# A change to a kernel

A Trainium2 kernel in raw Bass. Each change is traced through the code before it is run; then its result is given, and at the end why.

## The inputs

The reference program's inputs, by name, type and shape:

~~~text
x: float32 [2, 512, 128]
itok_B_6_14: int32 [2]
condB_theta: float32 [2]
condB_phi: float32 [2]
L0_cond_ln_g: float32 [128]
L0_cond_ln_b: float32 [128]
L0_cond_subj_emb: float32 [32, 64]
L0_cond_hyp_w1: float32 [64, 128]
L0_cond_hyp_b1: float32 [128]
L0_cond_hyp_w2: float32 [128, 128]
L0_cond_hyp_b2: float32 [128]
L0_cond_sty_w1: float32 [128, 64]
L0_cond_sty_b1: float32 [64]
L0_cond_sty_w2: float32 [64, 256]
L0_cond_sty_b2: float32 [256]
L0_cond_router_w: float32 [128, 8]
L0_cond_exp_w1: float32 [8, 128, 512]
L0_cond_exp_b1: float32 [8, 512]
L0_cond_exp_w2: float32 [8, 512, 128]
L0_cond_exp_b2: float32 [8, 128]
~~~

## The kernel

This version passes the check below. Parts that the changes do not touch are left out, as marked.

~~~python
import math
from contextlib import ExitStack
import concourse.bass as bass
from concourse import mybir
ALU = mybir.AluOpType
ACT = mybir.ActivationFunctionType
AX_X = mybir.AxisListType.X
F32 = mybir.dt.float32
F32R = mybir.dt.float32r
I32 = mybir.dt.int32
P = 128
B = 2
T = 512
TT = T // P
E = 8
FF = 512
FC = FF // P
S = 32
SE = 64
SH = 128
UE = B * FC
UP = 2 * UE
GP = 2 * B
PAIRS = E // 2
# ... lines 25 to 28 left out
NT = 2
# ... lines 30 to 37 left out
LN_EPS = 1e-5
TIME_EPS = 1e-8
GAMMA_EPS = 1e-8
# ... lines 41 to 49 stand in the diff
            return ctx.enter_context(nc.sbuf_tensor(name, shape, dtype))
        def sem(name):
            return ctx.enter_context(nc.semaphore(name))
        x_tok = sb("x_tok", [P, B * TT, P])
        xn_tok = sb("xn_tok", [P, B * TT, P])
        w_raw = sb("w_raw", [P, E, 2 * FF])
        w_hi = [sb(f"w_hi{i}", [P, 2 * FF], F32R) for i in range(2)]
        w_lo = [sb(f"w_lo{i}", [P, 2 * FF], F32R) for i in range(2)]
        b1_now = [sb(f"b1_now{i}", [P, FC]) for i in range(2)]
        h_all = sb("h_all", [P, B, T])
        h_hi = sb("h_hi", [P, B, T], F32R)
        h_lo = sb("h_lo", [P, B, T], F32R)
        hid = [sb(f"hid{i}", [P, T]) for i in range(NR)]
        hid_hi = [sb(f"hid_hi{i}", [P, T], F32R) for i in range(NZ)]
        hid_lo = [sb(f"hid_lo{i}", [P, T], F32R) for i in range(NZ)]
        weighted = [sb(f"weighted{i}", [P, T]) for i in range(NT)]
# ... lines 66 to 85 stand in the diff
        emb_t = sb("emb_t", [SE, B])
        hyp_1 = sb("hyp_1", [SH, B])
        hyp_2 = sb("hyp_2", [SH, B])
        sty_1 = sb("sty_1", [SH // 2, B])
        gamma = sb("gamma", [P, B])
        beta = sb("beta", [P, B])
        soft = sb("soft", [P, 4 * B])
# ... lines 93 to 101 stand in the diff
        part_odd = sb("part_odd", [P, 1], I32)
        rank_i = sb("rank_i", [P, B * TT, E], I32)
        rank = sb("rank", [P, B * TT, E])
# ... lines 105 to 109 left out
        rot = sb("rot", [P, B, P])
        rot_t = sb("rot_t", [P, B, P])
        r3 = [P, B * TT, E]
# ... lines 113 to 121 left out
        red = sb("red", [P, 10, B * TT])
        combine_t = sb("combine_t", [E, B * T])
        combine_dram = nc.dram_tensor("combine_dram", (E, B * T), F32, kind="Internal").ap()
# ... lines 125 to 145 stand in the diff
        w_rest_loaded = sem("w_rest_loaded")
        combine_stored = sem("combine_stored")
        cb_first_loaded = sem("cb_first_loaded")
        cb_second_loaded = sem("cb_second_loaded")
        cb_rest_loaded = sem("cb_rest_loaded")
        out_stored = sem("out_stored")
        consts_ready = sem("consts_ready")
        onehot_step = sem("onehot_step")
# ... lines 154 to 168 stand in the diff
        h_ready = sem("h_ready")
        h_hi_ready = sem("h_hi_ready")
        h_lo_ready = sem("h_lo_ready")
# ... lines 172 to 180 left out
        dve_step = sem("dve_step")
# ... lines 182 to 191 left out
        final_ready = sem("final_ready")
        out_by_act = sem("out_by_act")
        out_by_dve = sem("out_by_dve")
        b1_copied = sem("b1_copied")
        block = ctx.enter_context(nc.Block())
# ... lines 197 to 210 stand in the diff
            for e in range(E):
                loaded = cb_first_loaded if e == 0 else cb_second_loaded if e == 1 else cb_rest_loaded
# ... lines 213 to 243 stand in the diff
            nc.gpsimd.iota(rank_i[:, :, :], [[0, B * TT], [-1, E]], base=E, channel_multiplier=0)\
                .then_inc(consts_ready, 1)
            for m in (above, below):
                nc.gpsimd.memset(m[:, :], 0.0).then_inc(consts_ready, 1)
            for n, (m, base) in enumerate(((above, 1), (below, -1))):
                pool.wait_ge(consts_ready, 6 + n)
                nc.gpsimd.affine_select(out=m[:, :], in_=m[:, :], compare_op=ALU.not_equal, fill=1.0,
                                        base=base, pattern=[[-1, P]], channel_multiplier=1)\
                    .then_inc(consts_ready, 1)
            def split_low(i, k):
                for half in range(2):
                    cols = slice(half * FF, (half + 1) * FF)
                    pool.wait_ge(w_hi_ready, 4 * i + 2 * k + half + 1)
# ... lines 257 to 267 stand in the diff
                    .then_inc(y_added, 1)
            def pair(i, first=False, last=False):
# ... lines 270 to 277 stand in the diff
            split_low(0, 0)
            pair(0, first=True)
            with pool.Fori(1, PAIRS - 1) as i:
                pair(i)
            pair(PAIRS - 1, last=True)
# ... lines 283 to 333 stand in the diff
                    nc.scalar.copy(b1_now[k % 2][:, :], b1_cols[:, bass.ds((2 * i + k) * FC, FC)])\
                        .then_inc(b1_copied, 1)
                nc.scalar.activation(w_hi[k % 2][:, cols], w_raw[:, 2 * i + k, cols], ACT.Copy)\
                    .then_inc(w_hi_ready, 1)
            def hidden(i, k, first):
                u = UP * i + k
                bias = b1_now[k // UE][:, k % FC:k % FC + 1]
                act.wait_ge(z_ready, u + 1)
                if k % 2 == 0:
                    if not (first and k < NZ):
                        act.wait_ge(unit_done, u - NZ + 1)
                    nc.scalar.activation(hid_hi[k % NZ][:, :], z_ps[k % NZ][:, :], ACT.Relu, bias=bias)\
                        .then_inc(hi_by_act, 1)
                if not (first and k < NR):
# ... lines 348 to 368 stand in the diff
            def combine_columns():
                for b in range(B):
                    act.wait_ge(combine_t_ps, b + 1)
                    nc.scalar.copy(combine_t[:, b * T:(b + 1) * T], combine_ps[b][0:E, :])\
# ... lines 373 to 378 left out
            def pair(i, first=False, last=False):
                for k in range(UP):
                    if k % UE == 0:
                        act.wait_ge(b1_copied, 2 * i + k // UE + 1)
                    hidden(i, k, first)
                    if first and k in extra:
                        extra[k]()
                    half = k % UE - SPLIT_AT
# ... lines 387 to 407 stand in the diff
            def step(ins):
                done[0] += 1
                ins.then_inc(dve_step, 1)
                return done[0]
            def settle(ins):
                dve.wait_ge(dve_step, step(ins))
            def token_stats(b):
# ... lines 415 to 458 stand in the diff
                nc.vector.tensor_copy(h_hi[:, b, :], h_all[:, b, :]).then_inc(h_hi_ready, 1)
# ... lines 460 to 484 stand in the diff
            def reduce(m, src, op):
                settle(nc.vector.tensor_reduce(red[:, m, :], src[:, :, :], axis=AX_X, op=op))
            def tt(o, a, b_, op):
                settle(nc.vector.tensor_tensor(o[:, :, :], a[:, :, :], b_, op))
            def first_at(m, src, mask):
                reduce(m, src, ALU.max)
                tt(pick, src, over(m), ALU.is_equal)
                tt(pick, pick, rank[:, :, :], ALU.mult)
                reduce(m + 1, pick, ALU.max)
                tt(mask, rank, over(m + 1), ALU.is_equal)
            def route_a():
                dve.wait_ge(consts_ready, 5)
                settle(nc.vector.tensor_copy(rank[:, :, :], rank_i[:, :, :]))
                dve.wait_ge(logits_ready, B)
                settle(nc.vector.tensor_reduce(red[:, 0, :], logits_ps[:, 0:B * TT * E].rearrange("p (j e) -> p j e", e=E), axis=AX_X, op=ALU.max))
                nc.vector.tensor_tensor(shifted[:, :, :], logits_ps[:, 0:B * TT * E].rearrange("p (j e) -> p j e", e=E), over(0), ALU.subtract)\
                    .then_inc(shifted_ready, 1)
            def route_b():
                dve.wait_ge(e_prob_ready, 1)
                reduce(1, e_prob, ALU.add)
                settle(nc.vector.reciprocal(red[:, 2, :], red[:, 1, :]))
                tt(prob, e_prob, over(2), ALU.mult)
                first_at(3, prob, mask1)
            def route_c():
                settle(nc.vector.scalar_tensor_tensor(rest[:, :, :], mask1[:, :, :], -2.0, prob[:, :, :],
                                                      ALU.mult, ALU.add))
                first_at(5, rest, mask2)
                tt(mask1, mask1, mask2[:, :, :], ALU.add)
                tt(gates, prob, mask1[:, :, :], ALU.mult)
                reduce(7, gates, ALU.add)
                settle(nc.vector.reciprocal(red[:, 8, :], red[:, 7, :]))
                nc.vector.tensor_tensor(combine[:, :, :], gates[:, :, :], over(8), ALU.mult)\
                    .then_inc(combine_ready, 1)
            def sine_arguments():
                dve.wait_ge(angles_loaded, 32)
                dve.wait_ge(consts_ready, 4)
                settle(nc.vector.tensor_scalar(part[:, 1:2], part[:, 0:1], 2, None, ALU.bitwise_and))
                settle(nc.vector.tensor_scalar(part_odd[:, :], part[:, 0:1], 1, None, ALU.bitwise_and))
                settle(nc.vector.tensor_scalar(part_f[:, 1:2], part[:, 1:2], 0.5, None, ALU.mult))
                settle(nc.vector.tensor_scalar(part_f[:, 2:3], part_f[:, 1:2], -1.0, 1.0, ALU.mult, ALU.add))
                settle(nc.vector.tensor_copy(part_f[:, 3:4], part_odd[:, :]))
                settle(nc.vector.tensor_scalar(ang[:, 0, :], angles[:, 0, :], part_f[:, 2:3], None, ALU.mult))
                settle(nc.vector.scalar_tensor_tensor(ang[:, 1, :], angles[:, 1, :], part_f[:, 1:2], ang[:, 0, :],
                                                      ALU.mult, ALU.add))
                settle(nc.vector.tensor_scalar(ang[:, 2, :], ang[:, 1, :], 1 / (2 * math.pi), ROUND,
                                               ALU.mult, ALU.add))
# ... lines 531 to 541 left out
            def rotations():
                dve.wait_ge(sines_ready, 1)
                dve.wait_ge(consts_ready, 9)
                settle(nc.vector.tensor_scalar(ang[:, 0, :], ang[:, 6, :], part_f[:, 3:4], None, ALU.mult))
                settle(nc.vector.tensor_tensor(ang[:, 1, :], ang[:, 0, :], ang[:, 6, :], ALU.subtract))
                for b in range(B):
                    settle(nc.vector.tensor_scalar(rot_t[:, b, :], ident[:, :], ang[:, 7, b:b + 1], None, ALU.mult))
                for b in range(B):
                    settle(nc.vector.scalar_tensor_tensor(rot[:, b, :], below[:, :], ang[:, 0, b:b + 1],
                                                          rot_t[:, b, :], ALU.mult, ALU.add))
                for b in range(B):
                    settle(nc.vector.scalar_tensor_tensor(rot_t[:, b, :], above[:, :], ang[:, 1, b:b + 1],
                                                          rot[:, b, :], ALU.mult, ALU.add))
                for b in range(B):
                    nc.vector.tensor_copy(rot[:, b, :], rot_t[:, b, :]).then_inc(rot_ready, 1)
            extra = {LOGITS_AT: route_a, EXP_AT: route_b, EXP_AT + 1: route_c, SINE_ARGUMENTS_AT: sine_arguments,
                     SINES_AT + 1: rotations}
            def split_unit(i, k, first):
                dve.wait_ge(hid_ready, UP * i + k + 1)
                if not (first and k < NZ):
# ... lines 562 to 565 left out
                nc.vector.tensor_tensor(hid_lo[k % NZ][:, :], hid[k % NR][:, :],
                                        hid_hi[k % NZ][:, :].bitcast(F32), ALU.subtract).then_inc(lo_ready, 1)
            def weigh_group(i, q, first=False):
                b, e = q % B, 2 * i + q // B
                dve.wait_ge(unit_done, UP * i + (q + 1) * FC)
                if not (first and q < NT):
                    dve.wait_ge(y_added, GP * i + q - NT + 1)
                nc.vector.scalar_tensor_tensor(weighted[q % NT][:, :], o_ps[q % NO][:, :],
                                               b2_cols[:, bass.ds(e, 1)],
                                               combine_all[:, e, b * T:(b + 1) * T], ALU.add, ALU.mult)\
                    .then_inc(weighted_ready, 1)
            first_weighed = {FIRST_WEIGH_AT: 0, FIRST_WEIGH_AT + 1: 1, UP - FC + WEIGH_AT: 2}
            for k in range(UP):
                split_unit(0, k, first=True)
                if k in extra:
                    extra[k]()
                if k in first_weighed:
# ... lines 583 to 587 left out
                    weigh_group(0, q, first=True)
            dve.wait_ge(cb_rest_loaded, (E - 2) * 16)
            with dve.Fori(1, PAIRS) as i:
                for k in range(UP):
                    split_unit(i, k, first=False)
                    if k % FC == WEIGH_AT:
# ... lines 594 to 601 stand in the diff
                return nc.tensor.matmul(o, l, r, start=start, stop=stop)
# ... lines 603 to 635 stand in the diff
                    pe.wait_ge(w_lo_ready, 4 * i + 2 * parity + 1)
                if not (first and k < NZ):
# ... lines 638 to 645 stand in the diff
                    pe.wait_ge(h_hi_ready, b + 1)
                mm(z, w_hi[parity][:, cols], h_hi[:, b, :], True, False)
                mm(z, w_lo[parity][:, cols], h_hi[:, b, :], False, False)
                if first and k in (0, FC):
                    pe.wait_ge(h_lo_ready, b + 1)
                mm(z, w_hi[parity][:, cols], h_lo[:, b, :], False, True).then_inc(z_ready, 1)
            def second_product(i, k, first=False):
                parity, c = k // UE % 2, k % FC
                if k % UE == 0:
                    pe.wait_ge(w_lo_ready, 4 * i + 2 * parity + 2)
                if c == 0:
                    if not first:
                        pe.wait_ge(weighted_ready, GP * i + k // FC - NO + 1)
                    elif k >= 2 * FC:
                        pe.wait_ge(combine_t_ready, k // FC - 1)
                o = o_ps[k // FC % NO][:, :]
                cols = slice(FF + c * P, FF + (c + 1) * P)
                pe.wait_ge(hi_by_act if k % 2 == 0 else hi_by_dve, UP // 2 * i + k // 2 + 1)
                mm(o, w_hi[parity][:, cols], hid_hi[k % NZ][:, :], c == 0, False)
                mm(o, w_lo[parity][:, cols], hid_hi[k % NZ][:, :], False, False)
                pe.wait_ge(lo_ready, UP * i + k + 1)
# ... lines 667 to 682 stand in the diff
                    m.then_inc(combine_t_ps, 1)
            for k in range(UP):
                first_product(0, k, first=True)
                if k in (FC - 2, FC):
                    logits(k // FC)
                if k >= LEAD:
                    second_product(0, k - LEAD, first=True)
                if k == COMBINE_T_AT - 1:
                    combine_transposes()
            with pe.Fori(1, PAIRS) as i:
                for k in range(UP):
                    first_product(i, k, first=False)
                    second_product(i, k - LEAD)
            for k in range(-LEAD, 0):
                second_product(PAIRS, k)
# ... lines 698 to 728 stand in the diff
~~~

## The check

Each version is built for the chip and then run in the instruction-level simulator with its race detector on. The run must end, and the outputs must be finite and agree with the reference within bounds. A version can fail by a data race, a semaphore race, a deadlock, NaN or inf, wrong values, a read of memory that it has not written, or a refusal by the build. The simulator fills memory that was never written with NaN and refuses most reads of bytes that still belong to an earlier tile. The race detector takes semaphore waits and drains, with what follows from them, as order. Queue order serves between TensorE's matmuls and transposes, except in the row-tile case below; on another engine it does not order a compute instruction's write after an earlier compute instruction's read, whatever the distance. It also counts as data races, when nothing orders them, two engines on one PSUM bank and 32-partition quadrant, reads included; two matmuls from different row tiles of one tiling mode into one bank and quadrant; and two Pool instructions in which different Q7 cores both read or both write the same 16 partitions, the cores being counted from each operand's start partition. A wait on an engine's compute instruction covers its earlier compute instructions. Most reads of SBUF or PSUM bytes last written under another tensor's name are refused, padding included.

## Change 1, to the kernel above

~~~diff
--- before.py
+++ after.py
@@ -41,9 +41,16 @@
 ROUND = 1.5 * 2.0 ** 23
 TWO_PI_HIGH = 6.28125
 TWO_PI_LOW = 2 * math.pi - TWO_PI_HIGH
-def conditioned_experts_kernel(nc, x, subject_ids, theta, phi, ln_g, ln_b, subj_emb, hyp_w1, hyp_b1,
-                               hyp_w2, hyp_b2, sty_w1, sty_b1, sty_w2, sty_b2, router_w, exp_w1,
-                               exp_b1, exp_w2, exp_b2, out):
+PACK = {}
+for _name, _rows, _cols in (
+        ("subj_emb", S, SE), ("hyp_w1", SE, SH), ("hyp_b1", SH, 1), ("hyp_b2", SH, 1), ("ln_g", P, 1), ("ln_b", P, 1),
+        ("sty_b1", SH // 2, 1), ("sty_b2", P, 2), ("router_w", P, E), ("exp_b1", P, E * FC), ("exp_b2", P, E),
+        ("hyp_w2", SH, SH), ("sty_w1", SH, SH // 2), ("sty_w2", SH // 2, 2 * P)):
+    _start = max((s + c for _, s, c in PACK.values()), default=0)
+    PACK[_name] = (_rows, _start, _cols)
+PACK_FIRST = PACK["hyp_w2"][1]
+PACK_COLS = max(s + c for _, s, c in PACK.values())
+def conditioned_experts_kernel(nc, x_tokens, x_features, subject_ids, theta, phi, params, exp_w, out):
     ctx = ExitStack()
     with ctx:
         def sb(name, shape, dtype=F32):
@@ -66,20 +73,13 @@
         y_sum = sb("y_sum", [P, B, T])
         combine_all = sb("combine_all", [P, E, B * T])
         out_tok = sb("out_tok", [P, B, T])
-        exp_b_rows = sb("exp_b_rows", [E * FC + E, P])
-        exp_b_cols = sb("exp_b_cols", [P, E * FC + E])
-        b1_cols = exp_b_cols[:, 0:E * FC]
-        b2_cols = exp_b_cols[:, E * FC:E * FC + E]
-        ln_cols = sb("ln_cols", [P, 2])
-        hyp_b_cols = sb("hyp_b_cols", [P, 2])
-        sty_b1_col = sb("sty_b1_col", [SE, 1])
-        sty_b2_cols = sb("sty_b2_cols", [P, 2])
-        emb = sb("emb", [S, SE])
-        hyp_w1_s = sb("hyp_w1_s", [SE, SH])
-        hyp_w2_s = sb("hyp_w2_s", [SH, SH])
-        sty_w1_s = sb("sty_w1_s", [SH, SH // 2])
-        sty_w2_s = sb("sty_w2_s", [SH // 2, 2 * P])
-        router_s = sb("router_s", [P, E])
+        packed = sb("packed", [P, PACK_COLS])
+        def param(name):
+            rows, start, cols = PACK[name]
+            return packed[0:rows, start:start + cols]
+        b1_cols = param("exp_b1")
+        b2_cols = param("exp_b2")
+        ln_g, ln_b = param("ln_g"), param("ln_b")
         ids = sb("ids", [S, B], I32)
         ids_f = sb("ids_f", [S, B])
         onehot = sb("onehot", [S, B])
@@ -93,9 +93,11 @@
         stats = sb("stats", [P, B * TT, 6])
         mean_var = sb("mean_var", [P, B * TT, 2])
         tok_s = sb("tok_s", [P, B, 8, TT])
+        VAR, LN, SEED, SQUARE, HALF_VAR, SQUARE_VAR, RSTD, SHIFT = range(8)
         t_stats = sb("t_stats", [P, B, 6])
         t_mv = sb("t_mv", [P, B, 2])
-        t_s = sb("t_s", [P, B, 16])
+        t_s = sb("t_s", [P, B, 10])
+        MEAN, SHIFTED, SCALE, BIAS = 3, 7, 8, 9
         g_cols = sb("g_cols", [P, 6])
         part = sb("part", [P, 2], I32)
         part_f = sb("part_f", [P, 4])
@@ -125,21 +127,16 @@
         z_ps = [ctx.enter_context(nc.psum_tensor(f"z_ps{i}", [P, T], F32)) for i in range(NZ)]
         o_ps = [ctx.enter_context(nc.psum_tensor(f"o_ps{i}", [P, T], F32)) for i in range(NO)]
         xn_t = [o_ps[0], o_ps[1]]
-        x_t = [o_ps[2], o_ps[3]]
         small_ps = z_ps[2]
-        bias_ps = z_ps[3]
         logits_ps = o_ps[2]
         combine_ps = [o_ps[2], o_ps[3]]
-        final_ps = [[o_ps[0], o_ps[1]], [z_ps[0], z_ps[1]]]
+        final_ps = [o_ps[0], z_ps[0]]
+        final_rest_ps = [o_ps[1], z_ps[1]]
         x_loaded = [sem(f"x_loaded{b}") for b in range(B)]
         subject_loaded = sem("subject_loaded")
-        hyp1_loaded = sem("hyp1_loaded")
-        hyp2_loaded = sem("hyp2_loaded")
-        sty_w_loaded = sem("sty_w_loaded")
-        sty_b_loaded = sem("sty_b_loaded")
-        ln_loaded = sem("ln_loaded")
-        exp_b_loaded = sem("exp_b_loaded")
-        router_loaded = sem("router_loaded")
+        params_loaded = sem("params_loaded")
+        params2_loaded = sem("params2_loaded")
+        y_init = sem("y_init")
         angles_loaded = sem("angles_loaded")
         w_first_loaded = sem("w_first_loaded")
         w_second_loaded = sem("w_second_loaded")
@@ -154,15 +151,13 @@
         subject_mm = sem("subject_mm")
         subject_act = sem("subject_act")
         soft_step = sem("soft_step")
-        bias_t = sem("bias_t")
-        bias_ready = sem("bias_ready")
         style_ready = sem("style_ready")
         tok_var = sem("tok_var")
         tok_seed = sem("tok_seed")
-        xn_ready = sem("xn_ready")
+        tok_rstd = sem("tok_rstd")
+        xn_by_dve = sem("xn_by_dve")
+        xn_by_act = sem("xn_by_act")
         xn_t_ready = sem("xn_t_ready")
-        x_t_ready = sem("x_t_ready")
-        y_init = sem("y_init")
         t_var = sem("t_var")
         t_seed = sem("t_seed")
         affine_ready = sem("affine_ready")
@@ -197,14 +192,21 @@
         HALF = T // 2
         @block.sync
         def _(sp):
-            for b in range(B):
-                sp.dma_start(x_tok[:, b * TT:(b + 1) * TT, :],
-                             x[b].rearrange("(p t) d -> p t d", t=TT)).then_inc(x_loaded[b], 16)
-            for e in range(E):
-                loaded = w_first_loaded if e == 0 else w_second_loaded if e == 1 else w_rest_loaded
-                sp.dma_start(w_raw[:, e, 0:FF], exp_w1[e]).then_inc(loaded, 16)
-                sp.dma_start(w_raw[:, e, FF:2 * FF].rearrange("p (c d) -> p c d", c=FC),
-                             exp_w2[e].rearrange("(c p) d -> p c d", p=P)).then_inc(loaded, 16)
+            def load_x(b):
+                sp.dma_start(x_tok[:, b * TT:(b + 1) * TT, :], x_tokens[:, b]).then_inc(x_loaded[b], 16)
+            def load_w(e, loaded):
+                sp.dma_start(w_raw[:, e, :], exp_w[e]).then_inc(loaded, 16)
+            load_x(0)
+            sp.dma_start(ids[:, :], subject_ids.rearrange("(o b) -> o b", o=1).to_broadcast([S, B]))\
+                .then_inc(subject_loaded, 16)
+            sp.dma_start(packed[:, 0:PACK_FIRST], params[:, 0:PACK_FIRST]).then_inc(params_loaded, 16)
+            load_x(1)
+            sp.dma_start(packed[:, PACK_FIRST:], params[:, PACK_FIRST:]).then_inc(params2_loaded, 16)
+            load_w(0, w_first_loaded)
+            load_w(1, w_second_loaded)
+            sp.dma_start(y_sum[:, :, :], x_features).then_inc(y_init, 16)
+            for e in range(2, E):
+                load_w(e, w_rest_loaded)
             sp.wait_ge(combine_t_ready, B)
             sp.dma_start(combine_dram, combine_t[:, :]).then_inc(combine_stored, 16)
             sp.wait_ge(combine_stored, 16)
@@ -213,31 +215,24 @@
                 sp.dma_start(combine_all[:, e, :],
                              combine_dram[e:e + 1, :].to_broadcast([P, B * T])).then_inc(loaded, 16)
             for b in range(B):
-                out_b = out[b].rearrange("(p t) d -> p (t d)", t=TT)
                 sp.wait_ge(out_by_act, b + 1)
-                sp.dma_start(out_b[:, 0:HALF], out_tok[:, b, 0:HALF]).then_inc(out_stored, 16)
+                sp.dma_start(out[:, b, 0:HALF], out_tok[:, b, 0:HALF]).then_inc(out_stored, 16)
             sp.wait_ge(out_stored, 2 * B * 16)
         @block.gpsimd
         def _(pool):
-            pool.dma_start(sty_w1_s[:, :], sty_w1).then_inc(sty_w_loaded, 16)
-            pool.dma_start(sty_w2_s[:, :], sty_w2).then_inc(sty_w_loaded, 16)
             nc.gpsimd.iota(part[:, 0:1], [[0, 1]], base=0, channel_multiplier=1).then_inc(consts_ready, 1)
             nc.gpsimd.memset(ident[:, :], 0.0).then_inc(consts_ready, 1)
             pool.wait_ge(consts_ready, 2)
             nc.gpsimd.affine_select(out=ident[:, :], in_=ident[:, :], compare_op=ALU.not_equal, fill=1.0,
                                     base=0, pattern=[[-1, P]], channel_multiplier=1).then_inc(consts_ready, 1)
             nc.gpsimd.tensor_copy(part_f[:, 0:1], part[:, 0:1]).then_inc(consts_ready, 1)
-            pool.wait_ge(subject_loaded, 32)
+            pool.wait_ge(subject_loaded, 16)
             nc.gpsimd.tensor_scalar(ids_f[:, :], ids[:, :], float(S - 1), 0.0, ALU.min, ALU.max)\
                 .then_inc(onehot_step, 1)
             pool.wait_ge(onehot_step, 1)
             pool.wait_ge(consts_ready, 4)
             nc.gpsimd.tensor_scalar(onehot[:, :], ids_f[:, :], part_f[0:S, 0:1], None, ALU.is_equal)\
                 .then_inc(onehot_step, 1)
-            pool.dma_start(exp_b_rows[0:E * FC, :], exp_b1.rearrange("e (c p) -> (e c) p", p=P))\
-                .then_inc(exp_b_loaded, 16)
-            pool.dma_start(exp_b_rows[E * FC:E * FC + E, :], exp_b2).then_inc(exp_b_loaded, 16)
-            pool.dma_start(router_s[:, :], router_w).then_inc(router_loaded, 16)
             for n, a in enumerate((theta, phi)):
                 pool.dma_start(angles[:, n, :], a.rearrange("(o b) -> o b", o=1).to_broadcast([P, B]))\
                     .then_inc(angles_loaded, 16)
@@ -257,11 +252,11 @@
                     nc.gpsimd.tensor_tensor(w_lo[k % 2][:, cols], w_raw[:, 2 * i + k, cols],
                                             w_hi[k % 2][:, cols].bitcast(F32), ALU.subtract)\
                         .then_inc(w_lo_ready, 1)
-            def add_group(i, q):
+            def add_group(i, q, first=False):
                 pool.wait_ge(weighted_ready, GP * i + q + 1)
                 b = q % B
-                if isinstance(i, int) and GP * i + q < B:
-                    pool.wait_ge(y_init, b + 1)
+                if first:
+                    pool.wait_ge(y_init, 16)
                 else:
                     pool.wait_ge(y_added, GP * i + q - B + 1)
                 nc.gpsimd.tensor_tensor(y_sum[:, b, :], y_sum[:, b, :], weighted[q % NT][:, :], ALU.add)\
@@ -270,8 +265,8 @@
                 if not first:
                     add_group(i, -1)
                 split_low(i, 1)
-                add_group(i, 0)
-                add_group(i, 1)
+                add_group(i, 0, first)
+                add_group(i, 1, first)
                 if not last:
                     split_low(i, 2)
                     add_group(i, 2)
@@ -283,51 +278,53 @@
         @block.scalar
         def _(act):
             nc.scalar.preload_act_table_set("natural_log_exp_and_others")
-            act.dma_start(ids[:, :], subject_ids.rearrange("(o b) -> o b", o=1).to_broadcast([S, B]))\
-                .then_inc(subject_loaded, 16)
-            act.dma_start(emb[:, :], subj_emb).then_inc(subject_loaded, 16)
-            act.dma_start(hyp_w1_s[:, :], hyp_w1).then_inc(hyp1_loaded, 16)
-            act.dma_start(hyp_b_cols[:, 0:1], hyp_b1.rearrange("(p o) -> p o", o=1)).then_inc(hyp1_loaded, 16)
-            act.dma_start(hyp_w2_s[:, :], hyp_w2).then_inc(hyp2_loaded, 16)
-            act.dma_start(hyp_b_cols[:, 1:2], hyp_b2.rearrange("(p o) -> p o", o=1)).then_inc(hyp2_loaded, 16)
-            act.dma_start(ln_cols[:, 0:1], ln_g.rearrange("(p o) -> p o", o=1)).then_inc(ln_loaded, 16)
-            act.dma_start(ln_cols[:, 1:2], ln_b.rearrange("(p o) -> p o", o=1)).then_inc(ln_loaded, 16)
-            act.dma_start(sty_b1_col[:, :], sty_b1.rearrange("(p o) -> p o", o=1)).then_inc(sty_b_loaded, 16)
-            for n in range(2):
-                act.dma_start(sty_b2_cols[:, n:n + 1], sty_b2[n * P:(n + 1) * P].rearrange("(p o) -> p o", o=1))\
-                    .then_inc(sty_b_loaded, 16)
             def seed(b):
                 act.wait_ge(tok_var, b + 1)
-                nc.scalar.activation(tok_s[:, b, 1, :], tok_s[:, b, 0, :], ACT.Ln).then_inc(tok_seed, 1)
+                nc.scalar.activation(tok_s[:, b, LN, :], tok_s[:, b, VAR, :], ACT.Ln).then_inc(tok_seed, 1)
                 act.wait_ge(tok_seed, 2 * b + 1)
-                nc.scalar.activation(tok_s[:, b, 2, :], tok_s[:, b, 1, :], ACT.Exp, scale=-0.5)\
+                nc.scalar.activation(tok_s[:, b, SEED, :], tok_s[:, b, LN, :], ACT.Exp, scale=-0.5)\
                     .then_inc(tok_seed, 1)
+            def normalise_half(b):
+                act.wait_ge(tok_rstd, 2 * (b + 1))
+                for t in range(TT // 2, TT):
+                    nc.scalar.activation(xn_tok[:, b * TT + t, :], x_tok[:, b * TT + t, :], ACT.Identity,
+                                         scale=tok_s[:, b, RSTD, t:t + 1], bias=tok_s[:, b, SHIFT, t:t + 1])\
+                        .then_inc(xn_by_act, 1)
+            def time_seed(b):
+                act.wait_ge(t_var, b + 1)
+                nc.scalar.activation(t_s[:, b, LN:LN + 1], t_s[:, b, VAR:VAR + 1], ACT.Ln).then_inc(t_seed, 1)
+                act.wait_ge(t_seed, 2 * b + 1)
+                nc.scalar.activation(t_s[:, b, SEED:SEED + 1], t_s[:, b, LN:LN + 1], ACT.Exp, scale=-0.5)\
+                    .then_inc(t_seed, 1)
+            def h_float(b):
+                act.wait_ge(affine_ready, 2 * (b + 1))
+                nc.scalar.activation(h_all[:, b, :], xn_t[b][:, :], ACT.Identity,
+                                     scale=t_s[:, b, SCALE:SCALE + 1], bias=t_s[:, b, BIAS:BIAS + 1])\
+                    .then_inc(h_ready, 1)
             act.wait_ge(subject_mm, 1)
             nc.scalar.copy(emb_t[:, :], small_ps[0:SE, 0:B]).then_inc(subject_act, 1)
+            act.wait_ge(subject_mm, 2)
+            nc.scalar.activation(hyp_1[:, :], small_ps[:, 2:2 + B], ACT.Relu, bias=param("hyp_b1"))\
+                .then_inc(subject_act, 1)
             seed(0)
-            act.wait_ge(subject_mm, 2)
-            nc.scalar.activation(hyp_1[:, :], small_ps[:, 2:2 + B], ACT.Relu, bias=hyp_b_cols[:, 0:1])\
+            act.wait_ge(subject_mm, 3)
+            nc.scalar.activation(hyp_2[:, :], small_ps[:, 4:4 + B], ACT.Identity, bias=param("hyp_b2"))\
+                .then_inc(subject_act, 1)
+            normalise_half(0)
+            act.wait_ge(subject_mm, 4)
+            nc.scalar.activation(sty_1[:, :], small_ps[0:SH // 2, 6:6 + B], ACT.Relu, bias=param("sty_b1"))\
                 .then_inc(subject_act, 1)
             seed(1)
-            act.wait_ge(subject_mm, 3)
-            nc.scalar.activation(hyp_2[:, :], small_ps[:, 4:4 + B], ACT.Identity, bias=hyp_b_cols[:, 1:2])\
-                .then_inc(subject_act, 1)
-            act.wait_ge(subject_mm, 4)
-            act.wait_ge(sty_b_loaded, 48)
-            nc.scalar.activation(sty_1[:, :], small_ps[0:SH // 2, 6:6 + B], ACT.Relu, bias=sty_b1_col[:, :])\
-                .then_inc(subject_act, 1)
             act.wait_ge(subject_mm, 5)
             graw, braw = small_ps[:, 8:8 + B], small_ps[:, 10:10 + B]
-            bias = sty_b2_cols[:, 0:1]
-            nc.scalar.activation(soft[:, 0:B], graw, ACT.Abs, bias=bias).then_inc(soft_step, 1)
-            nc.scalar.activation(soft[:, 3 * B:4 * B], graw, ACT.Relu, bias=bias).then_inc(soft_step, 1)
+            gamma_b, beta_b = param("sty_b2")[:, 0:1], param("sty_b2")[:, 1:2]
+            nc.scalar.activation(soft[:, 0:B], graw, ACT.Abs, bias=gamma_b).then_inc(soft_step, 1)
+            nc.scalar.activation(soft[:, 3 * B:4 * B], graw, ACT.Relu, bias=gamma_b).then_inc(soft_step, 1)
             act.wait_ge(soft_step, 1)
             nc.scalar.activation(soft[:, B:2 * B], soft[:, 0:B], ACT.Exp, scale=-1.0).then_inc(soft_step, 1)
+            nc.scalar.activation(beta[:, :], braw, ACT.Identity, bias=beta_b).then_inc(soft_step, 1)
             act.wait_ge(soft_step, 3)
             nc.scalar.activation(soft[:, 2 * B:3 * B], soft[:, B:2 * B], ACT.Ln, bias=1.0).then_inc(soft_step, 1)
-            nc.scalar.activation(beta[:, :], braw, ACT.Identity, bias=sty_b2_cols[:, 1:2]).then_inc(soft_step, 1)
-            act.wait_ge(bias_t, 1)
-            nc.scalar.copy(exp_b_cols[:, :], bias_ps[:, 0:E * FC + E]).then_inc(bias_ready, 1)
             def split_high(i, k, half):
                 cols = slice(half * FF, (half + 1) * FF)
                 if half == 0:
@@ -348,21 +345,14 @@
                     act.wait_ge(lo_ready, u - NR + 1)
                 nc.scalar.activation(hid[k % NR][:, :], z_ps[k % NZ][:, :], ACT.Relu, bias=bias)\
                     .then_inc(hid_ready, 1)
-            act.wait_ge(w_first_loaded, 32)
-            act.wait_ge(bias_ready, 1)
-            for b in range(B):
-                split_high(0, 0, b)
-                act.wait_ge(t_var, b + 1)
-                nc.scalar.activation(t_s[:, b, 1:2], t_s[:, b, 0:1], ACT.Ln).then_inc(t_seed, 1)
-                act.wait_ge(t_seed, 2 * b + 1)
-                nc.scalar.activation(t_s[:, b, 2:3], t_s[:, b, 1:2], ACT.Exp, scale=-0.5).then_inc(t_seed, 1)
-            for b in range(B):
-                act.wait_ge(affine_ready, 2 * (b + 1))
-                nc.scalar.activation(h_all[:, b, :], xn_t[b][:, :], ACT.Identity, scale=t_s[:, b, 8:9],
-                                     bias=t_s[:, b, 10:11]).then_inc(h_ready, 1)
-            for b in range(B):
-                act.wait_ge(x_t_ready, b + 1)
-                nc.scalar.copy(y_sum[:, b, :], x_t[b][:, :]).then_inc(y_init, 1)
+            act.wait_ge(w_first_loaded, 16)
+            split_high(0, 0, 0)
+            time_seed(0)
+            split_high(0, 0, 1)
+            h_float(0)
+            normalise_half(1)
+            time_seed(1)
+            h_float(1)
             def exponentials():
                 act.wait_ge(shifted_ready, 1)
                 nc.scalar.activation(e_prob[:, :, :], shifted[:, :, :], ACT.Exp).then_inc(e_prob_ready, 1)
@@ -387,21 +377,20 @@
                     if half in (0, 1) and not (last and k >= UE):
                         if first and half == 0:
                             if k < UE:
-                                act.wait_ge(w_second_loaded, 32)
+                                act.wait_ge(w_second_loaded, 16)
                             else:
-                                act.wait_ge(w_rest_loaded, (E - 2) * 32)
+                                act.wait_ge(w_rest_loaded, (E - 2) * 16)
                         split_high(i, k // UE + 1, half)
             pair(0, first=True)
             with act.Fori(1, PAIRS - 1) as i:
                 pair(i)
             pair(PAIRS - 1, last=True)
             for b in range(B):
-                act.wait_ge(final_ready, b + 1)
-                nc.scalar.copy(out_tok[:, b, 0:HALF], final_ps[b][0][:, 0:HALF]).then_inc(out_by_act, 1)
+                act.wait_ge(final_ready, 2 * b + 1)
+                nc.scalar.copy(out_tok[:, b, 0:HALF], final_ps[b][:, 0:HALF]).then_inc(out_by_act, 1)
             for b in range(B):
-                out_b = out[b].rearrange("(p t) d -> p (t d)", t=TT)
                 act.wait_ge(out_by_dve, b + 1)
-                act.dma_start(out_b[:, HALF:T], out_tok[:, b, HALF:T]).then_inc(out_stored, 16)
+                act.dma_start(out[:, b, HALF:T], out_tok[:, b, HALF:T]).then_inc(out_stored, 16)
         @block.vector
         def _(dve):
             done = [0]
@@ -415,44 +404,63 @@
                 dve.wait_ge(x_loaded[b], 16)
                 for t in range(TT):
                     n = step(nc.vector.bn_stats(stats[:, b * TT + t, :], x_tok[:, b * TT + t, :]))
+                return n - TT
+            def token_variances(b, n):
+                s = tok_s[:, b]
                 for t in range(TT):
-                    dve.wait_ge(dve_step, n - TT + 1 + t)
+                    dve.wait_ge(dve_step, n + 1 + t)
                     m = step(nc.vector.bn_aggr(mean_var[:, b * TT + t, :], stats[:, b * TT + t, :]))
                 dve.wait_ge(dve_step, m)
-                nc.vector.tensor_scalar(tok_s[:, b, 0, :], mean_var[:, b * TT:(b + 1) * TT, 1], LN_EPS, None,
-                                        ALU.add).then_inc(tok_var, 1)
-            def refine(y, v, a, c, r):
-                settle(nc.vector.tensor_tensor(a, y, y, ALU.mult))
-                settle(nc.vector.tensor_tensor(c, a, v, ALU.mult))
-                settle(nc.vector.tensor_scalar(a, c, -0.5, 1.5, ALU.mult, ALU.add))
-                settle(nc.vector.tensor_tensor(r, y, a, ALU.mult))
-            def normalise(b):
-                s = tok_s[:, b, :, :]
+                var = mean_var[:, b * TT:(b + 1) * TT, 1]
+                nc.vector.tensor_scalar(s[:, VAR, :], var, LN_EPS, None, ALU.add).then_inc(tok_var, 1)
+                dve.wait_ge(tok_var, b + 1)
+                step(nc.vector.tensor_scalar(s[:, HALF_VAR, :], s[:, VAR, :], -0.5, None, ALU.mult))
+            def token_rstd(b):
+                s = tok_s[:, b]
                 dve.wait_ge(tok_seed, 2 * (b + 1))
-                refine(s[:, 2, :], s[:, 0, :], s[:, 3, :], s[:, 4, :], s[:, 5, :])
-                for t in range(TT):
+                settle(nc.vector.tensor_tensor(s[:, SQUARE, :], s[:, SEED, :], s[:, SEED, :], ALU.mult))
+                settle(nc.vector.tensor_tensor(s[:, SQUARE_VAR, :], s[:, SQUARE, :], s[:, HALF_VAR, :], ALU.mult))
+                nc.vector.scalar_tensor_tensor(s[:, RSTD, :], s[:, SQUARE_VAR, :], 1.5, s[:, SEED, :],
+                                               ALU.add, ALU.mult).then_inc(tok_rstd, 1)
+                dve.wait_ge(tok_rstd, 2 * b + 1)
+                nc.vector.scalar_tensor_tensor(s[:, SHIFT, :], mean_var[:, b * TT:(b + 1) * TT, 0], -1.0,
+                                               s[:, RSTD, :], ALU.mult, ALU.mult).then_inc(tok_rstd, 1)
+            def normalise_half(b):
+                for t in range(TT // 2):
                     nc.vector.tensor_scalar(xn_tok[:, b * TT + t, :], x_tok[:, b * TT + t, :],
-                                            mean_var[:, b * TT + t, 0:1], s[:, 5, t:t + 1],
-                                            ALU.subtract, ALU.mult).then_inc(xn_ready, 1)
+                                            mean_var[:, b * TT + t, 0:1], tok_s[:, b, RSTD, t:t + 1],
+                                            ALU.subtract, ALU.mult).then_inc(xn_by_dve, 1)
             def time_stats(b):
+                s = t_s[:, b]
                 dve.wait_ge(xn_t_ready, b + 1)
                 settle(nc.vector.bn_stats(t_stats[:, b, :], xn_t[b][:, :]))
                 settle(nc.vector.bn_aggr(t_mv[:, b, :], t_stats[:, b, :]))
-                nc.vector.tensor_scalar(t_s[:, b, 0:1], t_mv[:, b, 1:2], g_cols[:, 0:1], TIME_EPS,
+                nc.vector.tensor_scalar(s[:, VAR:VAR + 1], t_mv[:, b, 1:2], g_cols[:, 0:1], TIME_EPS,
                                         ALU.mult, ALU.add).then_inc(t_var, 1)
-                settle(nc.vector.tensor_scalar(t_s[:, b, 6:7], t_mv[:, b, 0:1], ln_cols[:, 0:1], ln_cols[:, 1:2],
-                                               ALU.mult, ALU.add))
-                dve.wait_ge(style_ready, 3)
-                settle(nc.vector.tensor_scalar(t_s[:, b, 7:8], t_s[:, b, 6:7], ln_cols[:, 1:2],
-                                               g_cols[:, 4 + b:5 + b], ALU.subtract, ALU.mult))
+                step(nc.vector.tensor_scalar(s[:, MEAN:MEAN + 1], t_mv[:, b, 0:1], ln_g, ln_b,
+                                             ALU.mult, ALU.add))
+                dve.wait_ge(t_var, b + 1)
+                settle(nc.vector.tensor_scalar(s[:, HALF_VAR:HALF_VAR + 1], s[:, VAR:VAR + 1], -0.5, None,
+                                               ALU.mult))
+            def style():
+                dve.wait_ge(soft_step, 5)
+                settle(nc.vector.tensor_tensor(soft[:, 0:B], soft[:, 2 * B:3 * B], soft[:, 3 * B:4 * B], ALU.add))
+                settle(nc.vector.tensor_scalar(gamma[:, :], soft[:, 0:B], GAMMA_EPS, None, ALU.add))
+                step(nc.vector.tensor_scalar(g_cols[:, 2:4], gamma[:, :], ln_g, None, ALU.mult))
+                settle(nc.vector.tensor_scalar(g_cols[:, 4:6], gamma[:, :], -1.0, None, ALU.mult))
             def affine(b):
-                s = t_s[:, b, :]
+                s = t_s[:, b]
+                def col(n):
+                    return s[:, n:n + 1]
+                step(nc.vector.tensor_scalar(col(SHIFTED), col(MEAN), ln_b, g_cols[:, 4 + b:5 + b],
+                                             ALU.subtract, ALU.mult))
                 dve.wait_ge(t_seed, 2 * (b + 1))
-                refine(s[:, 2:3], s[:, 0:1], s[:, 3:4], s[:, 4:5], s[:, 5:6])
-                nc.vector.tensor_scalar(s[:, 8:9], s[:, 5:6], g_cols[:, 2 + b:3 + b], None, ALU.mult)\
+                settle(nc.vector.tensor_scalar(col(SQUARE_VAR), col(SEED), col(SEED), col(HALF_VAR),
+                                               ALU.mult, ALU.mult))
+                settle(nc.vector.tensor_scalar(col(RSTD), col(SQUARE_VAR), 1.5, col(SEED), ALU.add, ALU.mult))
+                nc.vector.tensor_scalar(col(SCALE), col(RSTD), g_cols[:, 2 + b:3 + b], None, ALU.mult)\
                     .then_inc(affine_ready, 1)
-                dve.wait_ge(soft_step, 5)
-                nc.vector.tensor_scalar(s[:, 10:11], s[:, 7:8], s[:, 5:6], beta[:, b:b + 1], ALU.mult, ALU.add)\
+                nc.vector.tensor_scalar(col(BIAS), col(SHIFTED), col(RSTD), beta[:, b:b + 1], ALU.mult, ALU.add)\
                     .then_inc(affine_ready, 1)
             def split_h(b):
                 dve.wait_ge(h_ready, b + 1)
@@ -460,25 +468,22 @@
                 dve.wait_ge(h_hi_ready, b + 1)
                 nc.vector.tensor_tensor(h_lo[:, b, :], h_all[:, b, :], h_hi[:, b, :].bitcast(F32), ALU.subtract)\
                     .then_inc(h_lo_ready, 1)
-            token_stats(0)
-            token_stats(1)
-            normalise(0)
-            normalise(1)
-            dve.wait_ge(ln_loaded, 32)
-            settle(nc.vector.tensor_tensor(g_cols[:, 0:1], ln_cols[:, 0:1], ln_cols[:, 0:1], ALU.mult))
-            dve.wait_ge(soft_step, 4)
-            nc.vector.tensor_tensor(soft[:, 0:B], soft[:, 2 * B:3 * B], soft[:, 3 * B:4 * B], ALU.add)\
-                .then_inc(style_ready, 1)
-            dve.wait_ge(style_ready, 1)
-            settle(nc.vector.tensor_scalar(gamma[:, :], soft[:, 0:B], GAMMA_EPS, None, ALU.add))
-            nc.vector.tensor_scalar(g_cols[:, 2:4], gamma[:, :], ln_cols[:, 0:1], None, ALU.mult)\
-                .then_inc(style_ready, 1)
-            nc.vector.tensor_scalar(g_cols[:, 4:6], gamma[:, :], -1.0, None, ALU.mult).then_inc(style_ready, 1)
+            n = token_stats(0)
+            token_variances(0, n)
+            n = token_stats(1)
+            token_rstd(0)
+            normalise_half(0)
+            token_variances(1, n)
+            dve.wait_ge(params_loaded, 16)
+            settle(nc.vector.tensor_tensor(g_cols[:, 0:1], ln_g, ln_g, ALU.mult))
             time_stats(0)
+            token_rstd(1)
+            style()
+            affine(0)
+            normalise_half(1)
+            split_h(0)
             time_stats(1)
-            affine(0)
             affine(1)
-            split_h(0)
             split_h(1)
             def over(m):
                 return red[:, m, :].unsqueeze(2).to_broadcast([P, B * TT, E])
@@ -594,8 +599,8 @@
                         weigh_group(i, k // FC - 1)
             weigh_group(PAIRS, -1)
             for b in range(B):
-                dve.wait_ge(final_ready, b + 1)
-                nc.vector.tensor_copy(out_tok[:, b, HALF:T], final_ps[b][1][:, 0:HALF]).then_inc(out_by_dve, 1)
+                dve.wait_ge(final_ready, 2 * b + 2)
+                nc.vector.tensor_copy(out_tok[:, b, HALF:T], final_rest_ps[b][:, 0:HALF]).then_inc(out_by_dve, 1)
         @block.tensor
         def _(pe):
             def mm(o, l, r, start=True, stop=True):
@@ -603,33 +608,27 @@
             def transposed(o, i, n=P):
                 return nc.tensor.transpose(o, i, ident[0:n, 0:n])
             pe.wait_ge(onehot_step, 2)
-            pe.wait_ge(subject_loaded, 32)
-            mm(small_ps[0:SE, 0:B], emb[:, :], onehot[:, :]).then_inc(subject_mm, 1)
-            pe.wait_ge(hyp1_loaded, 32)
+            pe.wait_ge(params_loaded, 16)
+            mm(small_ps[0:SE, 0:B], param("subj_emb"), onehot[:, :]).then_inc(subject_mm, 1)
             pe.wait_ge(subject_act, 1)
-            mm(small_ps[:, 2:2 + B], hyp_w1_s[:, :], emb_t[:, :]).then_inc(subject_mm, 1)
-            pe.wait_ge(consts_ready, 4)
-            for b in range(B):
-                pe.wait_ge(x_loaded[b], 16)
-                for t in range(TT):
-                    m = transposed(x_t[b][:, t * P:(t + 1) * P], x_tok[:, b * TT + t, :])
-                m.then_inc(x_t_ready, 1)
-            pe.wait_ge(hyp2_loaded, 32)
+            mm(small_ps[:, 2:2 + B], param("hyp_w1"), emb_t[:, :]).then_inc(subject_mm, 1)
+            pe.wait_ge(params2_loaded, 16)
             pe.wait_ge(subject_act, 2)
-            mm(small_ps[:, 4:4 + B], hyp_w2_s[:, :], hyp_1[:, :]).then_inc(subject_mm, 1)
-            pe.wait_ge(sty_w_loaded, 32)
+            mm(small_ps[:, 4:4 + B], param("hyp_w2"), hyp_1[:, :]).then_inc(subject_mm, 1)
             pe.wait_ge(subject_act, 3)
-            mm(small_ps[0:SH // 2, 6:6 + B], sty_w1_s[:, :], hyp_2[:, :]).then_inc(subject_mm, 1)
+            mm(small_ps[0:SH // 2, 6:6 + B], param("sty_w1"), hyp_2[:, :]).then_inc(subject_mm, 1)
             pe.wait_ge(subject_act, 4)
-            mm(small_ps[:, 8:8 + B], sty_w2_s[:, 0:P], sty_1[:, :])
-            mm(small_ps[:, 10:10 + B], sty_w2_s[:, P:2 * P], sty_1[:, :]).then_inc(subject_mm, 1)
+            mm(small_ps[:, 8:8 + B], param("sty_w2")[:, 0:P], sty_1[:, :])
+            mm(small_ps[:, 10:10 + B], param("sty_w2")[:, P:2 * P], sty_1[:, :]).then_inc(subject_mm, 1)
+            pe.wait_ge(consts_ready, 3)
             for b in range(B):
                 for t in range(TT):
-                    pe.wait_ge(xn_ready, b * TT + t + 1)
+                    if t < TT // 2:
+                        pe.wait_ge(xn_by_dve, b * TT // 2 + t + 1)
+                    else:
+                        pe.wait_ge(xn_by_act, b * TT // 2 + t - TT // 2 + 1)
                     m = transposed(xn_t[b][:, t * P:(t + 1) * P], xn_tok[:, b * TT + t, :])
                 m.then_inc(xn_t_ready, 1)
-            pe.wait_ge(exp_b_loaded, 32)
-            transposed(bias_ps[:, 0:E * FC + E], exp_b_rows[:, :], E * FC + E).then_inc(bias_t, 1)
             def first_product(i, k, first):
                 parity, b, c = k // UE, k // FC % B, k % FC
                 if k % UE == 0:
@@ -638,8 +637,6 @@
                     pe.wait_ge(hid_ready, UP * i + k - NZ + 1)
                 elif k == 2:
                     pe.wait_ge(soft_step, 5)
-                elif k == 3:
-                    pe.wait_ge(bias_ready, 1)
                 z = z_ps[k % NZ][:, :]
                 cols = slice(c * P, (c + 1) * P)
                 if first and k in (0, FC):
@@ -667,16 +664,14 @@
                 mm(o, w_hi[parity][:, cols], hid_lo[k % NZ][:, :], False, c == FC - 1).then_inc(unit_done, 1)
             def logits(b):
                 if b == 0:
-                    pe.wait_ge(router_loaded, 16)
-                    pe.wait_ge(y_init, 1)
+                    pe.wait_ge(params_loaded, 16)
                 pe.wait_ge(h_ready, b + 1)
                 for j in range(b * TT, (b + 1) * TT):
                     m = mm(logits_ps[:, j * E:(j + 1) * E], h_all[:, b, (j % TT) * P:(j % TT + 1) * P],
-                           router_s[:, :])
+                           param("router_w"))
                 m.then_inc(logits_ready, 1)
             def combine_transposes():
                 pe.wait_ge(combine_ready, 1)
-                pe.wait_ge(y_init, B)
                 for b in range(B):
                     for t in range(TT):
                         m = transposed(combine_ps[b][0:E, t * P:(t + 1) * P], combine[:, b * TT + t, :])
@@ -698,31 +693,46 @@
             pe.wait_ge(rot_ready, B)
             pe.wait_ge(weighted_ready, E * B - B)
             pe.wait_ge(hid_ready, E * UE)
-            HT = TT // 2
             for b in range(B):
+                halves = [(final_ps[b], slice(0, HALF)), (final_rest_ps[b], slice(HALF, T))]
                 pe.wait_ge(y_added, E * B - 2 * B + b + 1)
-                for t in range(TT):
-                    mm(final_ps[b][t // HT][:, t % HT * P:(t % HT + 1) * P], y_sum[:, b, t * P:(t + 1) * P],
-                       rot[:, b, :], t % HT == 0, False)
+                for bank, cols in halves:
+                    mm(bank[:, 0:HALF], rot[:, b, :], y_sum[:, b, cols], True, False)
                 pe.wait_ge(weighted_ready, E * B - B + b + 1)
-                for t in range(TT):
-                    m = mm(final_ps[b][t // HT][:, t % HT * P:(t % HT + 1) * P],
-                           weighted[b][:, t * P:(t + 1) * P], rot[:, b, :], False, t % HT == HT - 1)
-                m.then_inc(final_ready, 1)
-_INS = ["x", "itok_B_6_14", "condB_theta", "condB_phi", "L0_cond_ln_g", "L0_cond_ln_b", "L0_cond_subj_emb",
-        "L0_cond_hyp_w1", "L0_cond_hyp_b1", "L0_cond_hyp_w2", "L0_cond_hyp_b2", "L0_cond_sty_w1",
-        "L0_cond_sty_b1", "L0_cond_sty_w2", "L0_cond_sty_b2", "L0_cond_router_w", "L0_cond_exp_w1",
-        "L0_cond_exp_b1", "L0_cond_exp_w2", "L0_cond_exp_b2"]
+                for bank, cols in halves:
+                    mm(bank[:, 0:HALF], rot[:, b, :], weighted[b][:, cols], False, True).then_inc(final_ready, 1)
 def kernel(**inputs):
     import numpy as np
     import concourse.bacc as bacc
     from concourse.bass_utils import run_bass_kernel_spmd
+    own = {k.removeprefix("L0_cond_"): np.asarray(v) for k, v in inputs.items()}
+    columns = {
+        "subj_emb": own["subj_emb"], "hyp_w1": own["hyp_w1"], "hyp_w2": own["hyp_w2"],
+        "sty_w1": own["sty_w1"], "sty_w2": own["sty_w2"], "router_w": own["router_w"],
+        "hyp_b1": own["hyp_b1"][:, None], "hyp_b2": own["hyp_b2"][:, None], "sty_b1": own["sty_b1"][:, None],
+        "ln_g": own["ln_g"][:, None], "ln_b": own["ln_b"][:, None],
+        "sty_b2": own["sty_b2"].reshape(2, P).T,
+        "exp_b1": own["exp_b1"].reshape(E * FC, P).T,
+        "exp_b2": own["exp_b2"].T,
+    }
+    params = np.zeros((P, PACK_COLS), own["ln_g"].dtype)
+    for name, (rows, start, cols) in PACK.items():
+        params[0:rows, start:start + cols] = columns[name]
+    w2_rows = own["exp_w2"].reshape(E, FC, P, P).transpose(0, 2, 1, 3).reshape(E, P, FF)
+    arrays = {
+        "x_tokens": own["x"].reshape(B, TT, P, P).transpose(2, 0, 1, 3),
+        "x_features": own["x"].transpose(2, 0, 1),
+        "subject_ids": own["itok_B_6_14"],
+        "theta": own["condB_theta"],
+        "phi": own["condB_phi"],
+        "params": params,
+        "exp_w": np.concatenate([own["exp_w1"], w2_rows], axis=2),
+    }
+    arrays = {f"{k}_dram": np.ascontiguousarray(v) for k, v in arrays.items()}
     nc = bacc.Bacc("TRN2", target_bir_lowering=False, num_devices=1)
-    arrays, args = {}, []
-    for name in _INS:
-        a = np.ascontiguousarray(inputs[name])
-        arrays[f"in_{name}_dram"] = a
-        args.append(nc.dram_tensor(f"in_{name}_dram", a.shape, mybir.dt.from_np(a.dtype), kind="ExternalInput").ap())
-    out = nc.dram_tensor("out_dram", (B, T, P), F32, kind="ExternalOutput").ap()
+    args = [nc.dram_tensor(k, v.shape, mybir.dt.from_np(v.dtype), kind="ExternalInput").ap()
+            for k, v in arrays.items()]
+    out = nc.dram_tensor("out_dram", (P, B, T), F32, kind="ExternalOutput").ap()
     conditioned_experts_kernel(nc, *args, out)
-    return run_bass_kernel_spmd(nc, [arrays], core_ids=[0]).results[0]["out_dram"]
+    got = run_bass_kernel_spmd(nc, [arrays], core_ids=[0]).results[0]["out_dram"]
+    return np.ascontiguousarray(got.transpose(1, 2, 0))
~~~

### Trace

1. The hunks, in order.
 - PACK table and a new signature.
 - One `packed` tensor replaces the small parameter tensors.
 - Named columns for `tok_s` [P,B,8,TT] and `t_s` [P,B,10].
 - `x_t` and `bias_ps` are dropped; `final_ps` and `final_rest_ps` are re-paired over o_ps[0], o_ps[1], z_ps[0], z_ps[1].
 - Semaphores: `params_loaded`, `params2_loaded`, `tok_rstd`, `xn_by_dve`, `xn_by_act` are new, and `y_init` becomes a DMA count.
 - SP issues nearly all the loads, `y_sum` included. Pool loses its parameter DMAs and `add_group` gains `first`.
 - ACT: `normalise_half`, `time_seed` and `h_float` in a new order; weight waits go from 32 to 16 per expert.
 - DVE: a new Newton step, half of the normalising, a new order.
 - PE: no x or bias transposes; the final product has its operands swapped.
 - Host: packing and layouts.

2. PACK by hand: subj_emb 0-63, hyp_w1 64-191, hyp_b1 192, hyp_b2 193, ln_g 194, ln_b 195, sty_b1 196, sty_b2 197-198, router 199-206, exp_b1 207-238, exp_b2 239-246, hyp_w2 247-374, sty_w1 375-438, sty_w2 439-694. PACK_FIRST is 247 and PACK_COLS is 695. Both DMAs cover all 128 rows, with host zeros as padding, so no byte of `packed` stays unwritten. `exp_b1.reshape(32,128).T` is [128,32] and `sty_b2.reshape(2,P).T` is [128,2]; the shapes fit.

3. Does ACT read `packed` without a wait on `params_loaded`? Its first such read, `bias=param("hyp_b1")`, follows `act.wait_ge(subject_mm, 2)`. PE waits `params_loaded, 16` before the first product, so the load precedes subject_mm. `b1_cols` in `split_high` comes later on ACT. All the biases lie below column 247. DVE waits `params_loaded` itself before `ln_g`; PE waits `params2_loaded` before hyp_w2. Ordered.

4. Token layout. `reshape(B,TT,P,P).transpose(2,0,1,3)` puts token t*128+p at partition p, slot t. Transposing slot t into columns t*P gives token order, as `x_features` [d,b,token] has it. Were any consumer still on the old p*4+t order, values would mix. The router, combine columns and final product index columns by the same token, and the host returns `transpose(1,2,0)` of [P,B,T]. Consistent. Weights: `exp_w[e]` is [P,1024], with w2 as (p, c d), which is what the former rearranged load gave.

5. Token statistics. `token_stats(0)` returns n-TT, and `token_variances` waits n+1 to n+4 for its four bn_stats. For b=1 the saved n is older than the later steps, so those waits still name the right instructions. HALF_VAR is issued by `step` with no wait. Is it read stale? `token_rstd` settles SQUARE, a later DVE instruction, before SQUARE_VAR reads HALF_VAR, and that wait covers the earlier one. The Vector page of the Trainium skill says the DRAIN does not make a same-engine read after write safe, and each dependent pair here has such a wait: RSTD through `tok_rstd` 2b+1, SHIFT's reader on ACT through 2(b+1).
 Value: (seed²·(-0.5v)+1.5)·seed is the Newton step. ACT computes x·rstd + (-mean·rstd), DVE (x-mean)·rstd; these agree.

6. The time branch. MEAN is 3, HALF_VAR 4, SQUARE_VAR 5, RSTD 6, SHIFTED 7, SCALE 8, BIAS 9: no shared cell, ten columns. MEAN is unsettled, but the settle on HALF_VAR after it covers it. SHIFTED is read for BIAS only after two later settles. `g_cols[:, 2:4]` is covered by the settle on columns 4:6. Bias is (mean-ln_b)·(-gamma)·rstd+beta and scale is gamma·ln_g·rstd, as normalisation needs. `beta` is behind `soft_step, 5` in `style`, which now runs before `affine(0)`.

7. soft_step is re-numbered: Abs 1, Relu 2, Exp 3, beta 4, Ln 5. Ln waits 3, which is Exp. DVE waits 5, covering Ln and Relu, and its overwrite of `soft[:,0:B]` follows ACT's Exp read. PE's wait of 5 at k=2 covers beta, the last reader of z_ps[2].

8. Possible deadlock, walked through.
 - ACT: emb, hyp_1, seed(0) needs tok_var 1, given by DVE with no earlier ACT wait.
 - hyp_2, then normalise_half(0) needs tok_rstd 2, which needs only tok_seed 2 from ACT.
 - sty_1, then seed(1) needs tok_var 2: DVE reaches `token_variances(1)` after normalise_half(0).
 - PE ends subject_mm 5, then transposes b=0 on xn_by_dve 1,2 and xn_by_act 1,2.
 - DVE time_stats(0), token_rstd(1) on tok_seed 4, style, then affine(0) on t_seed 2 from time_seed(0).
 - PE at b=1 waits xn_by_dve 3,4: DVE gives them before `split_h(0)`. It waits xn_by_act 3,4: ACT gives them after h_float(0), which waits affine_ready 2.
 - time_seed(1), affine(1), h_float(1) follow. No cycle.

9. PSUM banks with their old waits removed. o_ps[2] and o_ps[3] lose x_t, so `logits` and `combine_transposes` need no `y_init`; combine_ready follows DVE's read of logits. z_ps[3] loses its bias use. Can `second_product` overwrite xn_t early? Group 0 needs hi_by_act 1, hence h_hi_ready 1, hence h_float(0) and the bn_stats before it. Group 1 (k=4..7) needs units of b=1, hence h_hi_ready 2, after h_float(1) read o_ps[1]. Both are closed. The ident wait drops from 4 to 3, but `onehot_step, 2` already follows Pool's wait on consts_ready 4.

10. `y_sum` is written by DMA, and `add_group(0,0,True)` and `(0,1,True)` wait `y_init, 16`. Group 2 waits y_added 1, group 3 waits 2, group 4 (i=1, q=0) waits 3. PE reads y_sum after y_added 13 and 14. Weight counts: one DMA per expert, so 16, 16 and 96.

11. Final product: `rot` as lhsT [d,d'] and y_sum [d,256 tokens] as rhs give out[d',token]. Banks for b=0 are o_ps[0] and o_ps[1]; for b=1, z_ps[0] and z_ps[1]. Each bank gets one start and one stop, with the two groups in separate banks, so the zero-region rule on the PSUM page is respected. final_ready counts 1,2,3,4: ACT waits 1 and 3, DVE 2 and 4, each naming its own bank. While ACT reads o_ps[0], PE works in o_ps[1] or z_ps. weighted_ready 14 and hid_ready 64 free these banks first. out_stored reaches 64, as waited.

12. Weighing. Left-out lines hold no use that the printed text points to of a removed name. `tok_s[:, b]` and `x_tokens[:, b]` index fewer dimensions than exist, in the usual array manner. The riskiest new access is the reuse of o_ps[0] and o_ps[1] amid the interleaved halves, closed by `pe.wait_ge(h_hi_ready, b + 1)`. The forecast is a pass.

Verdict before the run: it passes the check (chance of passing: 88 in 100).

### Result

The version passed the check.

## Why change 1 passed

A near version deadlocked:

~~~text
DeadlockException: Deadlock detected!
simulate(): machine quiescent with 40 timeline(s) still parked — deadlock:
  core 0 I-1094: parked on SemWait { wait: SyncWait { sync_type: semaphore, id: 124, ant_name: Some("xn_by_dve"), wait_mode: sem_ge_imm, wait_value: Some(3), wait_reg: None }, receive_overhead_ns: 29 }
  core 0 I-110: parked on SemWait { wait: SyncWait { sync_type: semaphore, id: 143, ant_name: Some("w_hi_ready"), wait_mode: sem_ge_imm, wait_value: Some(1), wait_reg: None }, receive_overhead_ns: 35 }
[cut]
~~~

From that version to this one:

~~~diff
--- before.py
+++ after.py
@@ -346,5 +346,5 @@
                 nc.scalar.activation(hid[k % NR][:, :], z_ps[k % NZ][:, :], ACT.Relu, bias=bias)\
                     .then_inc(hid_ready, 1)
-            act.wait_ge(w_first_loaded, 32)
+            act.wait_ge(w_first_loaded, 16)
             split_high(0, 0, 0)
             time_seed(0)
@@ -378,7 +378,7 @@
                         if first and half == 0:
                             if k < UE:
-                                act.wait_ge(w_second_loaded, 32)
+                                act.wait_ge(w_second_loaded, 16)
                             else:
-                                act.wait_ge(w_rest_loaded, (E - 2) * 32)
+                                act.wait_ge(w_rest_loaded, (E - 2) * 16)
                         split_high(i, k // UE + 1, half)
             pair(0, first=True)
~~~

The most breakable place is the count of the weight loads. Two transfers per expert became one: `sp.dma_start(w_raw[:, e, :], exp_w[e]).then_inc(loaded, 16)`. Expert 0 thus brings `w_first_loaded` to 16, expert 1 brings `w_second_loaded` to 16, and the other six bring `w_rest_loaded` to 96. ACT waits for exactly these: `act.wait_ge(w_first_loaded, 16)`, 16, and `(E - 2) * 16`.

The near version still waited for 32, 32 and 192. From the code, ACT would stop at the first of these, before `split_high(0, 0, 0)` and `time_seed(0)`. The message fits. `w_hi_ready` at 1 is likely Pool's wait in `split_low(0, 0)`, which ACT alone can meet. `xn_by_dve` at 3 is likely PE's wait for b=1, t=0 (4 // 2 + 0 + 1). DVE raises it in `normalise_half(1)`, after `affine(0)`, which waits `t_seed` 2 from `time_seed(0)`. ACT's own parked wait is not among the lines printed.

The deciding rule comes from the code: a wait passes only if the increments can reach its value. The Trainium skill's DMA page adds that the full 16 means all of one transfer's data has landed. The run is a simulator pass; nothing was run on a chip.

The trace in hindsight. The forecast was right. Step 10 decided it: "one DMA per expert, so 16, 16 and 96" matches both the increments and the waits, and the near version's deadlock turns on exactly those lines. Step 8's walk reached its end without naming `act.wait_ge(w_first_loaded, 16)`, the ACT wait on which the near version stops; step 10 supplies it. The pass settles, for the simulator, the split normalisation of step 8, the bank reuse of step 9 and the swapped final product of step 11. Step 12 chose the o_ps reuse as the riskiest access, while the near run points to the load counts. Step 12 also rested on left-out lines, for the absence of uses of removed names.

To carry over. When a change merges several DMA transfers into one on the same semaphore, recount the increments against every wait on that semaphore, on every engine, including those that multiply by the number of transfers.
